# A change to a kernel

A Trainium2 kernel in Tile. Each change is traced through the code before it is run; then its result is given, and at the end why.

## The inputs

From the reference program:

~~~python
kernel_name = 'mk_conv_attn_hybrid_d4_conv_nchw256_e68af1'
~~~

The reference program's inputs, by name, type and shape:

~~~text
x: float32 [4, 256, 32, 32]
L0_conv_norm_g: float32 [256]
L0_conv_norm_b: float32 [256]
L0_conv_in_w: float32 [772, 256]
L0_conv_conv_w: float32 [512, 4]
L0_conv_conv_b: float32 [512]
L0_conv_dt_bias: float32 [4]
L0_conv_A_log: float32 [4]
L0_conv_Dp: float32 [4]
L0_conv_rms_w: float32 [256]
L0_conv_out_w: float32 [256, 256]
L0_conv_se1_w: float32 [64, 256]
L0_conv_se1_b: float32 [64]
L0_conv_se2_w: float32 [256, 64]
L0_conv_se2_b: float32 [256]
L1_conv_g_w: float32 [1, 256]
L1_conv_g_b: float32 [1]
L1_conv_theta_w: float32 [1, 256]
L1_conv_theta_b: float32 [1]
L1_conv_phi_w: float32 [1, 256]
L1_conv_phi_b: float32 [1]
L1_conv_w_w: float32 [256, 1]
L1_conv_w_b: float32 [256]
L1_conv_bn_gamma: float32 [256]
L1_conv_bn_beta: float32 [256]
L2_attn_Wq: float32 [256, 256]
L2_attn_bq: float32 [256]
L2_attn_Wk: float32 [256, 256]
L2_attn_bk: float32 [256]
L2_attn_Wv: float32 [256, 256]
L2_attn_bv: float32 [256]
L2_ffn_Wg: float32 [256, 8]
L2_ffn_bg: float32 [8]
L2_ffn_W1: float32 [8, 256, 1024]
L2_ffn_b1: float32 [8, 1024]
L2_ffn_W2: float32 [8, 1024, 256]
L2_ffn_b2: float32 [8, 256]
L3_attn_W_qk: float32 [2, 256, 256]
L3_attn_b_qk: float32 [2, 256]
L3_attn_W_v: float32 [256, 256]
L3_attn_b_v: float32 [256]
L3_attn_gamma: float32 [256]
L3_attn_beta: float32 [256]
L3_ffn_U_i: float32 [256, 256]
L3_ffn_V_i: float32 [256, 256]
L3_ffn_b_i: float32 [256]
L3_ffn_U_f: float32 [256, 256]
L3_ffn_V_f: float32 [256, 256]
L3_ffn_b_f: float32 [256]
L3_ffn_U_c: float32 [256, 256]
L3_ffn_V_c: float32 [256, 256]
L3_ffn_b_c: float32 [256]
L3_ffn_U_o: float32 [256, 256]
L3_ffn_V_o: float32 [256, 256]
L3_ffn_b_o: float32 [256]
~~~

## The kernel

This version passes the check below. Parts that the changes do not touch are left out, as marked.

~~~python
from contextlib import ExitStack
from types import SimpleNamespace
import concourse.bass as bass
import concourse.tile as tile
from concourse import mybir
from concourse._compat import with_exitstack
from concourse.masks import make_identity, make_lower_triangular, make_upper_triangular
F32 = mybir.dt.float32
BF16 = mybir.dt.bfloat16
I32 = mybir.dt.int32
AF = mybir.ActivationFunctionType
ALU = mybir.AluOpType
# ... lines 13 to 15 left out
P = 128
B = 4
L = 1024
T = B * L
D = 256
C = D // P
W = 512
NBLK = T // W
BPI = L // W
NT = T // P
TPI = L // P
TPB = W // P
EPS = 1e-5
NH = 4
HD = 64
NXBC = 4
DCONV = 4
NSE = 64
E = 8
HID = 1024
NHC = HID // P
TW = 256
SUB = TW // P
NE = NT - TPI
EARLY = (2 * NE * P - E * (TW - 1)) // TW
TILES = (2 * T + E * (TW - 1)) // TW - EARLY
FIRM = 2 * T // TW + E // 2 - EARLY
G = 16
AWAY = 1024.0
NMOE = C * HID + NHC * D + NHC + D
NG = 3
# ... lines 47 to 53 stand in the diff
ROWS = {
    "dt_bias": 4, "A_log": 4, "Dp": 4, "g_b": 1, "theta_b": 1, "phi_b": 1,
    "bv": 256, "bg": 8, "b_v": 256, "b_lstm": 768,
}
NCOL = sum(COLS.values())
NROW = sum(ROWS.values())
IN_ORDER = {
    mybir.EngineType.PE, mybir.EngineType.DVE, mybir.EngineType.Activation, mybir.EngineType.Pool
}
NW = {"w_l0": 260 + 512 + 256 + 64, "w_l2": 768 + 8, "w_l3": 768, "w_u": 768, "w_v": 768}
ZDT = D + NH
def _bc(ap, axis, n):
    a = ap.unsqueeze(axis)
    shape = list(a.shape)
    shape[axis] = n
    return a.to_broadcast(shape)
def _setup(s):
# ... lines 71 to 73 left out
    rows = s.const.tile([P, NROW], F32, name="rows")
    nc.scalar.dma_start(rows, s.d["rows"].to_broadcast([P, NROW]))
    s.col, s.row = {}, {}
    for held, sizes, src in ((s.col, COLS, cols), (s.row, ROWS, rows)):
        at = 0
        for name, n in sizes.items():
            held[name] = src[:, at : at + n]
            at += n
    s.ident = s.const.tile([P, P], F32, name="ident")
    make_identity(nc, s.ident)
    s.upper = s.const.tile([P, P], F32, name="upper")
    make_upper_triangular(nc, s.upper, diag=True)
    s.lower = s.const.tile([P, P], F32, name="lower")
    make_lower_triangular(nc, s.lower, diag=False)
# ... lines 88 to 92 left out
    s.power = s.const.tile([P, TPI], F32, name="power")
# ... lines 94 to 96 left out
    s.acc = s.dram.tile([T + P, D], F32, name="acc")
    zero = s.const.tile([P, D + 2], F32, name="zero")
    nc.gpsimd.memset(zero, 0.0)
    for v in (s.xn, s.acc):
# ... lines 101 to 113 left out
def _normalise(s, pool, dst, src, mv):
    _scaled(s, dst, src, mv, _rstd(s, pool, mv))
# ... lines 116 to 121 left out
def _scaled(s, dst, src, mv, rstd):
    for j in range(dst.shape[1]):
        s.nc.vector.tensor_scalar(
            dst[:, j, :], src[:, j, :], mv[:, j, 0:1], rstd[:, j : j + 1],
            ALU.subtract, ALU.mult,
        )
def _turn(s, p, src, k):
    for j in range(src.shape[1]):
        s.nc.tensor.transpose(p[:, j, :], src[:, j, bass.ts(k, P)], s.ident)
def _layer0_and_1(s):
    nc, tc = s.nc, s.tc
    off = DCONV - 1
    with ExitStack() as ctx:
        keep = ctx.enter_context(tc.tile_pool(name="l0_keep", bufs=1))
        w = keep.tile([P, C, NW["w_l0"]], F32, name="w_l0")
# ... lines 137 to 150 stand in the diff
            zs=[keep.tile([P, TPI, D], F32, name=f"zs{b}") for b in range(B)],
            dtr=keep.tile([P, NT, NH], F32, name="dtr"),
            ss=keep.tile([P, NT], F32, name="ss"),
# ... lines 154 to 178 stand in the diff
        one = ctx.enter_context(tc.tile_pool(name="proj_one", bufs=1))
        pool = ctx.enter_context(tc.tile_pool(name="proj", bufs=2))
        ps = ctx.enter_context(tc.tile_pool(name="proj_ps", bufs=3, space=PSUM))
        turner = one.tile([P, C, 3 + P], F32, name="turner")
        for k in range(C):
# ... lines 184 to 189 stand in the diff
            x = pool.tile([P, C, W], F32, name="x", bufs=3)
            for k in range(C):
                nc.sync.dma_start(x[:, k, :], s.d["x"][b, k * P : (k + 1) * P, t0 : t0 + W])
            for j in range(TPB):
                n = i * TPB + j
                p = ps.tile([P, C, 3 + P], F32, name="p_x", bufs=2)
                for k in range(C):
                    nc.tensor.matmul(
                        p[:, k, :], x[:, k, bass.ts(j, P)], turner[:, k, :], start=True, stop=True
                    )
                nc.scalar.copy(s.rows[:, n, :].rearrange("p (k q) -> p k q", k=C), p[:, :, 3:])
                nc.vector.tensor_copy(v.of_x[:, n], p[:, :, :3])
            at = slice(i * TPB, (i + 1) * TPB)
            held[i] = _moments(s, pool, lambda j: s.rows[:, i * TPB + j, :], TPB)
            un = pool.tile([P, TPB, D], F32, name="un")
            _normalise(s, pool, un, s.rows[:, at, :], held[i])
            nc.gpsimd.tensor_add(s.rows[:, at, :], s.rows[:, at, :], _bc(v.beta, 1, TPB))
            held[i] = un
        def turn(i):
            u = pool.tile([P, C, W], F32, name="u")
            for k in range(C):
                p = ps.tile([P, W], F32, name="p_w", bufs=4)
                _turn(s, p.rearrange("p (j t) -> p j t", t=P), held[i], k)
                nc.scalar.activation(
                    u[:, k, :], p, AF.Identity,
                    bias=s.col["norm_b"][:, k : k + 1], scale=s.col["norm_g"][:, k : k + 1],
                )
            held[i] = u
        def project(i):
            u = held.pop(i)
            b, t0 = divmod(i * W, L)
            for j in range(TPB):
                n = t0 // P + j
                p = ps.tile([P, ZDT], F32, name="p_z", bufs=2)
                for k in range(C):
                    nc.tensor.matmul(
                        p, u[:, k, bass.ts(j, P)], v.w_zdt[:, k, :], start=k == 0, stop=k == C - 1
                    )
                nc.scalar.activation(v.zs[b][:, n, :], p[:, :D], AF.Silu)
                nc.vector.tensor_add(v.dtr[:, b * TPI + n, :], p[:, D:], s.row["dt_bias"])
            for m in range(NXBC):
                p = ps.tile([P, W], F32, name="p_w", bufs=4)
                for k in range(C):
                    nc.tensor.matmul(
                        p, v.w_xbc[:, k, bass.ts(m, P)], u[:, k, :], start=k == 0, stop=k == C - 1
                    )
# ... lines 236 to 253 stand in the diff
        for i in range(NBLK):
            if i + 2 < NBLK:
                load(i + 2)
            if i + 1 < NBLK:
                turn(i + 1)
# ... lines 259 to 266 stand in the diff
    dt = keep.tile(shape, F32, name="dt")
    a = keep.tile(shape, F32, name="a")
    head = keep.tile(shape, F32, name="head")
    total = keep.tile(shape, F32, name="total")
    tail = keep.tile(shape, F32, name="tail")
    e = pool.tile(shape, F32, name="e", bufs=1)
    nc.vector.scalar_tensor_tensor(e, dtr, -1.0, dtr, ALU.mult, ALU.max)
    nc.scalar.activation(e, e, AF.Exp, scale=-1.0)
    e1 = pool.tile(shape, F32, name="e1", bufs=1)
    nc.vector.tensor_scalar_add(e1, e, 1.0)
    num = pool.tile(shape, F32, name="num", bufs=1)
    nc.scalar.activation(num, e1, AF.Ln)
    none = pool.tile(shape, F32, name="none", bufs=1)
    nc.vector.tensor_single_scalar(none, e1, 1.0, ALU.is_equal)
    nc.vector.tensor_add(num, num, none)
    den = pool.tile(shape, F32, name="den", bufs=1)
    nc.vector.scalar_tensor_tensor(den, e1, -1.0, none, ALU.add, ALU.add)
    nc.vector.reciprocal(den, den)
    nc.vector.tensor_mul(num, num, den)
    nc.vector.tensor_mul(num, num, e)
    nc.vector.scalar_tensor_tensor(dt, dtr, 0.0, num, ALU.max, ALU.add)
    na = pool.tile([P, NH], F32, name="na")
    nc.scalar.activation(na, s.row["A_log"], AF.Exp)
    nc.vector.scalar_tensor_tensor(a, dt, -1.0, _bc(na, 1, NT), ALU.mult, ALU.mult)
    flat = a.rearrange("p n h -> p (n h)")
    for mat, dst in ((s.upper, head), (s.ones, total), (s.lower, tail)):
        p = ps.tile([P, ZDT], F32, name="p_z", bufs=2)[:, : NT * NH]
        nc.tensor.matmul(p, mat, flat, start=True, stop=True)
# ... lines 295 to 360 stand in the diff
        for j in range(TPB):
            n = i * TPB + j
            nc.vector.tensor_scalar_mul(diag[:, j, :], s.ident, rstd[:, n : n + 1])
        for k in range(C):
            p = small(P, W)
            for j in range(TPB):
                nc.tensor.matmul(
                    p[:, bass.ts(j, P)], v.zs[b][:, i * TPB + j, bass.ts(k, P)], diag[:, j, :],
                    start=True, stop=True,
                )
            nc.scalar.activation(
                yT[:, k, bass.ts(i, W)], p, AF.Identity, accum_out=part[:, k, i : i + 1]
# ... lines 373 to 416 stand in the diff
        pool = ctx.enter_context(tc.tile_pool(name="l1", bufs=1))
        ps = ctx.enter_context(tc.tile_pool(name="l1_ps", bufs=1, space=PSUM))
        def new(name, *shape):
            return pool.tile([P, *shape], F32, name=name)
        w2, wg = new("w2", C), new("wg", C)
        nc.gpsimd.tensor_mul(w2, s.col["w_w"], s.col["w_w"])
        nc.gpsimd.tensor_mul(wg, s.col["w_w"], s.col["bn_gamma"])
        all3 = new("all3", NT, 3)
        nc.vector.tensor_add(all3, v.of_x[:, :, 0, :], v.of_x[:, :, 1, :])
        nc.vector.tensor_add(all3, all3, v.of_y)
        g = new("g", NT)
        nc.vector.tensor_scalar(g, all3[:, :, 2], s.row["g_b"], 1.0 / L, ALU.add, ALU.mult)
        prod = new("prod", NT)
        nc.vector.scalar_tensor_tensor(
            prod, all3[:, :, 1], s.row["phi_b"], g, ALU.add, ALU.mult
        )
        dot = new("dot", B)
        nc.vector.tensor_reduce(dot, prod.rearrange("p (b n) -> p b n", b=B), AX.X, ALU.add)
# ... lines 435 to 437 left out
        nc.vector.scalar_tensor_tensor(
            y.rearrange("p (b n) -> p b n", b=B),
            all3[:, :, 0].rearrange("p (b n) -> p b n", b=B), s.row["theta_b"],
            _bc(dots, 2, TPI), ALU.add, ALU.mult,
        )
        def total(name, values):
            p = ps.tile([P, 1], F32, name=name)
            nc.tensor.matmul(p, s.ones, values, start=True, stop=True)
            mean = new(f"{name}_mean", 1)
            nc.vector.tensor_scalar_mul(mean, p, 1.0 / T)
            return mean
        part = new("part", 1)
        nc.vector.tensor_reduce(part, y, AX.X, ALU.add)
        mean = total("sum", part)
        nc.vector.tensor_scalar(y, y, mean, None, ALU.subtract)
        square = new("square", NT)
        part2 = new("part2", 1)
        nc.vector.scalar_tensor_tensor(square, y, 1.0, y, ALU.mult, ALU.mult, accum_out=part2)
        var = total("sum2", part2)
        scale = new("scale", C)
        nc.vector.tensor_scalar(scale, w2, var, EPS, ALU.mult, ALU.add)
        nc.gpsimd.tensor_tensor(scale, scale, s.power[:, :C], ALU.pow)
        nc.gpsimd.tensor_mul(scale, scale, wg)
        p = ps.tile([P, D], F32, name="p_row")
        for k in range(C):
            diag = new(f"diag{k}", P)
            nc.vector.tensor_scalar_mul(diag, s.ident, scale[:, k : k + 1])
            nc.tensor.matmul(p[:, bass.ts(k, P)], s.ones, diag, start=True, stop=True)
        s.l1_row = s.const.tile([P, D], F32, name="l1_row")
        nc.vector.tensor_copy(s.l1_row, p)
def _layer2_attention(s):
# ... lines 469 to 472 left out
    scale = D**-0.5
    own = s.choice = ExitStack()
    mine = own.enter_context(tc.tile_pool(name="choice", bufs=2))
    one = own.enter_context(tc.tile_pool(name="choice_ps", bufs=1, space=PSUM))
    with ExitStack() as ctx:
        keep = ctx.enter_context(tc.tile_pool(name="l2_keep", bufs=1))
        pool = ctx.enter_context(tc.tile_pool(name="l2", bufs=2))
        ps = ctx.enter_context(tc.tile_pool(name="l2_ps", bufs=2, space=PSUM))
        def wide():
            return ps.tile([P, W], F32, name="p_w", bufs=3)
        def slim():
            return wide()[:, :D]
        def single():
            return one.tile([P, W], F32, name="p_one")
        m_qk = keep.tile([P, C, D], F32, name="m_qk")
        b_qk = keep.tile([P, C], F32, name="b_qk")
        for m in range(C):
            p = slim()
            for k in range(C):
                nc.tensor.matmul(
                    p, wq[:, k, bass.ts(m, P)], wk[:, k, :], start=k == 0, stop=k == C - 1
                )
            nc.scalar.copy(m_qk[:, m, :], p)
            p = slim()
            for k in range(C):
                nc.tensor.matmul(
                    p[:, :1], wk[:, k, bass.ts(m, P)], s.col["bq"][:, k : k + 1],
# ... lines 500 to 502 left out
        def front(b):
            v = SimpleNamespace(
                u=pool.tile([P, C, L], F32, name="u"), q=pool.tile([P, C, L], F32, name="q"),
                v=pool.tile([P, TPI, D], F32, name="v"),
            )
            un = {}
            def norm(i, parts=1):
                n = b * TPI + i * TPB
                un[i] = pool.tile([P, TPB, D], F32, name="un")
                for lo in range(0, TPB, TPB // parts):
                    at = slice(lo, lo + TPB // parts)
                    mine = s.rows[:, n + at.start : n + at.stop, :]
                    for j in range(TPB // parts):
                        m = n + lo + j
                        nc.vector.scalar_tensor_tensor(
                            mine[:, j, :], s.l1_row, s.l1_y[:, m : m + 1], mine[:, j, :],
                            ALU.mult, ALU.add,
                        )
                    mv = _moments(s, pool, lambda j: mine[:, j, :], TPB // parts)
                    _normalise(s, pool, un[i][:, at, :], mine, mv)
            def turn(i):
                for k in range(C):
                    p = wide()
                    _turn(s, p.rearrange("p (j t) -> p j t", t=P), un[i], k)
                    dst = v.u[:, k, bass.ts(i, W)]
                    if k % 2:
                        nc.vector.tensor_copy(dst, p)
                    else:
                        nc.scalar.copy(dst, p)
            def query(i):
                for m in range(C):
                    p = wide()
                    for k in range(C):
                        nc.tensor.matmul(
                            p, m_qk[:, k, bass.ts(m, P)], v.u[:, k, bass.ts(i, W)],
# ... lines 538 to 556 left out
        def give(first, last, pool=mine, wide=wide):
# ... lines 558 to 562 left out
            held = {}
            def moments(lo, hi):
                mine = s.rows[:, lo:hi, :]
# ... lines 566 to 606 left out
        def scores(g):
# ... lines 608 to 620 left out
            total = pool.tile([P, 1], F32, name="total", bufs=4)
            nc.scalar.activation(
                pr, p.rearrange("p h w -> p (h w)"), AF.Exp, bias=top, scale=scale,
                accum_out=total,
# ... lines 625 to 627 left out
        def turned(pr):
            prT = pool.tile([P, TPI, P], F32, name="prT")
            for h in range(BPI):
# ... lines 631 to 635 left out
                dst = prT[:, h * TPB : (h + 1) * TPB, :].rearrange("p n t -> p (n t)")
# ... lines 637 to 654 left out
        now, before = scores(0), None
# ... lines 656 to 679 left out
        s.last = [lambda f=f: f() for f in give(NT - TPB, NT, wide=single)]
# ... lines 681 to 685 left out
        ps = ctx.enter_context(tc.tile_pool(name="moe_ps", bufs=2, space=PSUM))
# ... lines 687 to 743 left out
def _of_picks(s, pool, name, values, n):
    nc, v = s.nc, s.plan
    small = pool.tile([P, E], BF16, name=f"{name}_e")
    nc.vector.tensor_copy(small, values)
    mine = pool.tile([P, 2 * n, E], BF16, name="mine", bufs=1)
# ... lines 749 to 834 left out
def _table(s, pool, p_t, tab):
# ... lines 836 to 841 left out
    for g in range(2 * n // G):
# ... lines 843 to 847 left out
        right = pool.tile([P, G, 2, h], BF16, name="right")
# ... lines 849 to 863 left out
    row = pool.tile([P, h], F32, name="row", bufs=1)
# ... lines 865 to 874 left out
    v.before = pool.tile([P, NT + 1, E], F32, name="before")
# ... lines 876 to 885 left out
            ("rows", [tiles * SUB], I32), ("second", [tiles * SUB, 2], F32),
# ... lines 887 to 902 left out
def _fetch(s, pool):
# ... lines 904 to 915 left out
    def rows(tab, i):
# ... lines 917 to 924 left out
    f.weights, f.rows, f.at = weights, rows, at
# ... lines 926 to 931 left out
def _expert_tiles(s, pool, ps, tiles, aside=None):
# ... lines 933 to 944 left out
    for i, (tab, number) in enumerate(tiles):
        wt, mine = f.held.pop(0), f.got.pop(0)
# ... lines 947 to 966 left out
        for j in range(SUB):
# ... lines 968 to 974 left out
            tc.keep_in_program_order(
                nc.vector.scalar_tensor_tensor(
                    gate[:, :2], mine[j][:, D:], 1.0, tab.second[:, n, :], ALU.mult, ALU.mult,
                    accum_out=gate[:, 2:],
# ... lines 979 to 987 left out
def _layer3_attention(s):
# ... lines 989 to 991 left out
    with ExitStack() as ctx:
        u, a, lam, b_q = s.u, s.a, s.lam, s.b_q
        keep = ctx.enter_context(tc.tile_pool(name="l3_keep", bufs=1))
# ... lines 995 to 999 left out
        with ExitStack() as body:
            pool = body.enter_context(tc.tile_pool(name="l3", bufs=2))
            ps = body.enter_context(tc.tile_pool(name="l3_ps", bufs=2, space=PSUM))
            def front(b):
                un = pool.tile([P, TPI, D], F32, name="un")
                mine = s.rows[:, b * TPI : (b + 1) * TPI, :]
                for i in range(BPI):
# ... lines 1007 to 1011 left out
                    for k in range(C):
                        p = ps.tile([P, W], F32, name="p_w")
                        _turn(s, p.rearrange("p (j t) -> p j t", t=P), un[:, at, :], k)
                        dst = u[:, k, b * L + i * W : b * L + (i + 1) * W]
# ... lines 1016 to 1020 left out
                total = pool.tile([P, C], F32, name="total")
                for m in range(C):
# ... lines 1023 to 1032 left out
                    nc.scalar.activation(
                        key[:, m, :], p.rearrange("p i w -> p (i w)"), AF.Exp, bias=top,
                        accum_out=total[:, m : m + 1],
# ... lines 1036 to 1038 left out
            def back(b, un, key, total):
                kt = pool.tile([P, TPI, D], F32, name="kt")
                for n in range(0, TPI, 2):
# ... lines 1042 to 1047 left out
                    dst = kt[:, n : n + 2, :].rearrange("p n d -> p (n d)")
# ... lines 1049 to 1072 left out
            for _ in range(4):
                nc.tensor.matmul(p[:, :D], s.ident, s.rows[:, 0, :], start=True, stop=True)
            held = front(0)
            for b in range(B):
                after = front(b + 1) if b + 1 < B else None
                back(*held)
                held = after
        pool = ctx.enter_context(tc.tile_pool(name="l3_bn", bufs=2))
        ps = ctx.enter_context(tc.tile_pool(name="l3_bn_ps", bufs=2, space=PSUM))
        with tc.manual_schedule(engines=IN_ORDER):
            _layer3_first(s, pool, ps, bn, wq, wqT)
def _layer3_first(s, pool, ps, bn, wq, wqT):
# ... lines 1085 to 1087 left out
    for m in range(C):
        p = ps.tile([P, W], F32, name="p_w")
        for k in range(C):
            nc.tensor.matmul(
                p.rearrange("p (b t) -> p b t", b=B), wqT[:, k, bass.ts(m, P)],
# ... lines 1093 to 1095 left out
        nc.scalar.activation(
            q[:, m].rearrange("p b t -> p (b t)"), p, AF.Identity,
            bias=s.col["b_q"][:, m : m + 1],
        )
    p = ps.tile([P, W], F32, name="p_w")
    for _ in range(3):
        nc.tensor.matmul(p, s.ident, u[:, 0, :W], start=True, stop=True)
# ... lines 1103 to 1105 left out
    scale = pool.tile([P, C], F32, name="bn_scale", bufs=1)
    nc.gpsimd.tensor_scalar_add(scale, mv[:, :, 1], EPS)
    nc.gpsimd.tensor_tensor(scale, scale, s.power[:, :C], ALU.pow)
    nc.gpsimd.tensor_mul(scale, scale, s.col["gamma"])
    def matrices(b, ms):
        def mm(p):
            for i, m in enumerate(ms):
                for k in range(C):
                    nc.tensor.matmul(
                        p[:, bass.ts(i, D)], wq[:, k, bass.ts(m, P)], lam[:, k, b, :],
                        start=k == 0, stop=k == C - 1,
                    )
        def out(p):
            nc.scalar.copy(
# ... lines 1120 to 1123 left out
    def bias(b):
# ... lines 1125 to 1129 left out
        def out(p):
            nc.scalar.copy(s.bias[:, b, :], p[:, :D])
        return mm, out
    mine = s.rows.rearrange("p (b i) d -> p i b d", b=B)[:, 0]
# ... lines 1134 to 1143 left out
    def scaled(b):
        for m in range(C):
            v = lam[:, m, b, :]
            nc.vector.tensor_scalar(
                v, v, mv[:, m, 0:1], scale[:, m : m + 1], ALU.subtract, ALU.mult
            )
            nc.scalar.activation(v, v, AF.Identity, bias=s.col["beta"][:, m : m + 1])
    def added(b):
        nc.vector.tensor_add(mine[:, b, :], mine[:, b, :], p_u[b // 2][:, b % 2, :])
        stats = pool.tile([P, nc.vector.BN_STATS_DIM], F32, name="stats", bufs=4)
        nc.vector.bn_stats(stats, mine[:, b, :])
        nc.vector.bn_aggr(moments[:, b, :], stats)
    def normalised(first, last):
        at = slice(first, last)
        _normalise(s, pool, un[:, at, :], mine[:, at, :], moments[:, at, :])
    def turned(first, last):
        for k in range(C):
            for b in range(first, last):
                nc.tensor.transpose(p_t[k][:, bass.ts(b, P)], un[:, b, bass.ts(k, P)], s.ident)
# ... lines 1163 to 1178 left out
    p_t += [ps.tile([P, W], F32, name="p_w") for _ in range(C)]
    turned(0, B // 2)
    other()
    turned(B // 2, B)
    for k in range(C):
        dst = s.u3_first[:, k, :].rearrange("p (g b t) -> p b g t", b=B, t=SG)
        src = p_t[k].rearrange("p (b g t) -> p b g t", b=B, t=SG)
        if k % 2:
            nc.vector.tensor_copy(dst, src)
        else:
            nc.scalar.copy(dst, src)
    s.rest = [matrices(B - 1, list(range(C)))] + [bias(b) for b in range(B)]
def _lstm_constants(s, pool):
    nc = s.nc
    s.w_u, s.w_v = (pool.tile([P, C, NW[n]], F32, name=n) for n in ("w_u", "w_v"))
    for n, w in (("w_u", s.w_u), ("w_v", s.w_v)):
        nc.scalar.dma_start(w, s.d[n].rearrange("(k p) n -> p k n", p=P))
    for v in (s.w_u, s.w_v, s.row["b_lstm"].unsqueeze(1)):
        io = v.rearrange("p k (j g q) -> p (k j) g q", j=NJ, g=NG)[:, :, 1:, :]
        nc.vector.tensor_scalar_mul(io, io, 0.5)
    nc.vector.tensor_scalar_mul(s.w_v, s.w_v, 0.5)
    Q = NG * C * 32
    s.gate_bias = pool.tile([P, Q], F32, name="gate_bias")
    for j in range(NJ):
        at = slice(32 * j, 32 * (j + 1))
        nc.scalar.copy(s.gate_bias[at, :], s.row["b_lstm"][at, j * Q : (j + 1) * Q])
    s.top = pool.tile([P, P], F32, name="top_row")
    nc.vector.tensor_copy(s.top, s.ident[:, 0:1].to_broadcast([P, P]))
    s.pick = pool.tile([P, SG, NJ, 32], F32, name="pick")
    nc.gpsimd.memset(s.pick, 0.0)
    for t in range(SG):
        nc.vector.tensor_copy(
            s.pick[:, t, :, :B],
            s.ident.rearrange("p (j b t) -> p j b t", j=NJ, t=SG)[:, :, :, t],
        )
def _layer3_lstm(s):
    nc, tc = s.nc, s.tc
    w_u, w_v, bias, pick = s.w_u, s.w_v, s.gate_bias, s.pick
    S = C * B
    Q = NG * C * 32
    with ExitStack() as ctx:
        hp = ctx.enter_context(tc.tile_pool(name="lstm_h", bufs=1))
        pool = ctx.enter_context(tc.tile_pool(name="lstm", bufs=3))
        ps = ctx.enter_context(tc.tile_pool(name="lstm_ps", bufs=1, space=PSUM))
        hs = hp.tile([P, L, S], F32, name="hs")
        hv = hs.rearrange("p l (c b) -> p l c b", b=B)
        parts = [slice(g * C * 32, (g + 1) * C * 32) for g in range(NG)]
        pre = [
            [ps.tile([P, W], F32, name=f"pre{i}{g}")[:, : C * 32] for g in range(NG)]
# ... lines 1228 to 1234 left out
        def aside():
            return ps.tile([P, W], F32, name="p_a")
        u3 = {0: s.u3_first}
        def applied(i):
            u3[i] = pool.tile([P, C, W], F32, name="u3", bufs=2)
            by_group = u3[i].rearrange("p c (g b t) -> p c b g t", b=B, t=SG)
            steps = []
            for b in range(B):
                n = b * TPI + i
                v = SimpleNamespace()
                def product(h, k, b=b, n=n, v=v):
                    if h == 0 and k == 0:
                        v.p = ps.tile([P, W], F32, name="p_u")[:, :D]
                        v.mv = pool.tile([P, 2], F32, name="mv")
                        v.stats = pool.tile([P, C, nc.vector.BN_STATS_DIM], F32, name="stats")
                    nc.tensor.matmul(
                        v.p[:, bass.ts(h, P)], s.u[:, k, bass.ts(n, P)] if k < C else s.top,
                        s.a[:, k, b, bass.ts(h, P)] if k < C else s.bias[:, b, bass.ts(h, P)],
                        start=k == 0, stop=k == C,
                    )
                def add(h, n=n, v=v):
                    mine = s.rows[:, n, bass.ts(h, P)]
                    nc.vector.tensor_add(mine, mine, v.p[:, bass.ts(h, P)])
                def stats(h, n=n, v=v):
                    nc.vector.bn_stats(v.stats[:, h, :], s.rows[:, n, bass.ts(h, P)])
# ... lines 1260 to 1266 left out
                def norm(n=n, v=v):
                    v.un = pool.tile([P, D], F32, name="un")
                    nc.scalar.activation(
                        v.un, s.rows[:, n, :], AF.Identity, bias=v.mv[:, 0:1], scale=v.rstd
                    )
                def turn(k, v=v):
                    v.t = aside()[:, :P]
                    nc.tensor.transpose(v.t, v.un[:, bass.ts(k, P)], s.ident)
                def out(k, b=b, v=v):
                    nc.scalar.copy(
# ... lines 1277 to 1280 left out
                steps += [(None, None, f(g, h)) for g in (add, stats) for h in range(2)]
# ... lines 1282 to 1285 left out
        def inputs(i, now=False):
            xg[i] = pool.tile([P, Q], F32, name="xg", bufs=4)
            p = aside()[:, :Q]
            def mm(k):
                for j in range(NJ):
                    nc.tensor.matmul(
                        p[32 * j : 32 * (j + 1), :],
                        u3[i * SG // P][:, k, bass.ts(i % (P // SG), 32)],
                        w_u[:, k, j * Q : (j + 1) * Q], start=k == 0, stop=k == C - 1,
                    )
            def out():
                nc.scalar.copy(xg[i], p)
                nc.gpsimd.tensor_add(xg[i], xg[i], bias)
            if now:
                for k in range(C):
                    mm(k)
                nc.vector.tensor_add(xg[i], p, bias)
            return mm, out
        def residual(i):
            held = {}
            part = pool.tile([P, C, B, P], F32, name="part", bufs=2)
            def mm(c, b):
                held[c, b] = aside()[:, :P]
                nc.tensor.transpose(
                    held[c, b], s.rows[:, b * TPI + i, bass.ts(c, P)], s.ident
                )
            def out(c, b):
                nc.scalar.copy(part[:, c, b, :], held[c, b])
            def store(c, b, last):
                dst, h = part[:, c, b, :], hv[:, bass.ts(i, P), c, b]
                if last:
                    nc.vector.scalar_tensor_tensor(dst, h, 0.5, dst, ALU.mult, ALU.add)
                else:
                    half = pool.tile([P, P], F32, name="half")
                    nc.gpsimd.tensor_scalar_mul(half, h, 0.5)
                    nc.gpsimd.tensor_add(dst, dst, half)
                nc.sync.dma_start(s.out[b, c * P : (c + 1) * P, bass.ts(i, P)], part[:, c, b, :])
# ... lines 1323 to 1335 left out
        def begun():
            held = {}
# ... lines 1338 to 1348 left out
        for t in range(L):
# ... lines 1350 to 1359 left out
            elif i + 2 < L // SG and r in (1, 2):
# ... lines 1361 to 1379 left out
            if t + 1 < L:
# ... lines 1381 to 1383 left out
            col = pool.tile([P, 2 * C, 32], F32, name="col")
            for g in range(2):
                nc.vector.transpose(
                    col[:, g * C : (g + 1) * C, :].rearrange("p n r -> p (n r)"), pre[t % 2][g]
                )
            nc.scalar.activation(
# ... lines 1390 to 1392 left out
                col[:, :, :B], AF.Tanh,
            )
            row = pool.tile([P, C * 32], F32, name="row")
            nc.scalar.activation(row, pre[t % 2][2], AF.Tanh)
            scan = pool.tile([P, 3 * S], F32, name="scan")
            nc.vector.tensor_tensor_scan(
                scan, z[:, 0 : 3 * S], z[:, 26 : 26 + 3 * S], 0.0, ALU.mult, ALU.add
# ... lines 1400 to 1402 left out
            nc.scalar.activation(tc_, cell, AF.Tanh)
# ... lines 1404 to 1406 left out
            nc.vector.transpose(gate.rearrange("p n r -> p (n r)"), row)
            h = hs[:, t, :]
            nc.vector.scalar_tensor_tensor(
                h.rearrange("p (k b) -> p k b", k=C), gate[:, :, :B], 1.0,
                tc_.rearrange("p (k b) -> p k b", k=C), ALU.add, ALU.mult,
            )
            if t + 1 < L:
                nc.vector.scalar_tensor_tensor(
                    tri[(t + 1) % 2][:, 28:52:3], h, 0.5, cell, ALU.mult, ALU.mult
# ... lines 1416 to 1420 left out
            if stores and (t % 8 == 0 or t + 1 == L):
                for f, c, b in stores if t + 1 == L else [stores.pop(0)]:
                    f(c, b, t + 1 == L)
@with_exitstack
def conv_attn_hybrid_kernel(ctx: ExitStack, tc: tile.TileContext, d: dict, out: bass.AP):
    s = SimpleNamespace(tc=tc, nc=tc.nc, d=d, out=out)
    s.const = ctx.enter_context(tc.tile_pool(name="const", bufs=1))
    s.dram = ctx.enter_context(tc.tile_pool(name="dram", bufs=1, space=DRAM))
    rows = ExitStack()
    pool = rows.enter_context(tc.tile_pool(name="rows", bufs=1, side="right"))
    s.rows = pool.tile([P, NT, D], F32, name="rows")
    _setup(s)
    _layer0_and_1(s)
    s.wpool = ctx.enter_context(tc.tile_pool(name="weights", bufs=1))
    with tc.tile_pool(name="plan", bufs=1) as plan, tc.tile_pool(name="moe_in", bufs=1) as first:
# ... lines 1436 to 1440 left out
        rows.close()
        lstm = ctx.enter_context(tc.tile_pool(name="lstm_const", bufs=1, side="right"))
        _layer2_experts(s, lambda: _lstm_constants(s, lstm))
    pool = ctx.enter_context(tc.tile_pool(name="rows", bufs=1))
    s.rows = pool.tile([P, NT, D], F32, name="rows")
    first = [slice(n, n + TPB // 2) for n in range(0, TPI, TPB // 2)]
    for at in first + [slice(n, n + TPB) for n in range(TPI, NT, TPB)]:
        tc.nc.sync.dma_start(
            s.rows[:, at, :],
            s.acc[at.start * P : at.stop * P, :].rearrange("(j p) d -> p j d", p=P),
        )
    with tc.tile_pool(name="l3_u", bufs=1) as pool:
        s.u = pool.tile([P, C, T], F32, name="u")
        s.a = pool.tile([P, C, B, D], F32, name="a")
        s.bias = pool.tile([P, B, D], F32, name="bias")
        s.lam = pool.tile([P, C, B, D], F32, name="lam")
        s.b_q = pool.tile([P, C, P], F32, name="b_q")
        s.u3_first = pool.tile([P, C, W], F32, name="u3_first")
        _layer3_attention(s)
        _layer3_lstm(s)
def _layout(inputs):
    import numpy as np
    i = {k: np.asarray(v) for k, v in inputs.items()}
    l0, l1, l2 = (
        {k[len(p) :]: v for k, v in i.items() if k.startswith(p)}
        for p in ("L0_conv_", "L1_conv_", "L2_attn_")
    )
    moe, l3, lstm = (
        {k[len(p) :]: v for k, v in i.items() if k.startswith(p)}
        for p in ("L2_ffn_", "L3_attn_", "L3_ffn_")
    )
    def chunks(v):
        return v.reshape(-1, P).T
    def gates(name):
        v = np.stack([lstm[f"{name}_{g}"].reshape(-1, C, NJ, 32) for g in ("c", "i", "o")])
        return v.transpose(1, 3, 0, 2, 4).reshape(v.shape[1], -1)
    se1_b = np.zeros((P, 1), l0["se1_b"].dtype)
    se1_b[:NSE, 0] = l0["se1_b"]
    cols = {
# ... lines 1480 to 1485 stand in the diff
    }
    rows = {
        **{k: l0[k] for k in ("dt_bias", "A_log", "Dp")},
        **{k: l1[k] for k in ("g_b", "theta_b", "phi_b")},
        "bv": l2["bv"], "bg": moe["bg"], "b_v": l3["b_v"],
        "b_lstm": gates("b")[0],
    }
    in_w = l0["in_w"].T
    arrays = {
        "x": i["x"].reshape(B, D, L),
        "cols": np.concatenate([cols[k] for k in COLS], 1),
        "rows": np.concatenate([rows[k] for k in ROWS])[None],
        "w_l0": np.concatenate(
            [in_w[:, :D], in_w[:, D + 512 :], in_w[:, D : D + 512], l0["out_w"].T, l0["se1_w"].T], 1
# ... lines 1500 to 1506 stand in the diff
            [
                moe["W1"].reshape(E, C, P, HID).transpose(0, 2, 1, 3).reshape(E * P, -1),
                moe["W2"].reshape(E, NHC, P, D).transpose(0, 2, 1, 3).reshape(E * P, -1),
                moe["b1"].reshape(E, NHC, P).transpose(0, 2, 1).reshape(E * P, -1),
                np.repeat(moe["b2"], P, axis=0),
            ],
            1,
        ),
        "w_l3": np.concatenate([l3["W_qk"][0].T, l3["W_qk"][1], l3["W_v"]], 1),
        "w_q": l3["W_qk"][0],
        "w_u": gates("U"),
        "w_v": gates("V"),
    }
    return {k: np.ascontiguousarray(v) for k, v in arrays.items()}
def kernel(**inputs):
# ... lines 1522 to 1530 left out
    out = nc.dram_tensor("out_0_dram", (B, D, L), F32, kind="ExternalOutput").ap()
# ... lines 1532 to 1534 left out
    return r.results[0]["out_0_dram"].reshape(B, D, 32, 32)
~~~

## The check

Each version is built for the chip and then run in the instruction-level simulator with its race detector on. The run must end, and the outputs must be finite and agree with the reference within bounds. A version can fail by a data race, a semaphore race, a deadlock, NaN or inf, wrong values, a read of memory that it has not written, or a refusal by the build. The simulator fills memory that was never written with NaN and refuses most reads of bytes that still belong to an earlier tile. Tile gives a tile its slot at its first write; tiles of one tag take their slots in the order in which the code first writes them, while other ready work may be reordered; a deadlock over slots is found when the kernel is built.

## Change 1, to the kernel above

~~~diff
--- before.py
+++ after.py
@@ -47,7 +47,7 @@
 NJ = 4
 SG = 8
 COLS = {
-    "norm_g": 2, "norm_b": 2, "conv_w": 16, "conv_b": 4, "rms_w": 2, "se1_b": 1,
+    "norm_g": 2, "norm_b": 2, "conv_w": 16, "conv_b": 4, "rms_w": 2, "se1_b": 1, "se2_b": 2,
     "g_w": 2, "theta_w": 2, "phi_w": 2, "w_w": 2, "bn_gamma": 2,
     "bq": 2, "b_q": 2, "gamma": 2, "beta": 2,
 }
@@ -137,14 +137,16 @@
         nc.scalar.dma_start(w, s.d["w_l0"].rearrange("(k p) n -> p k n", p=P))
         se2 = keep.tile([NSE, D], F32, name="se2")
         nc.scalar.dma_start(se2, s.d["w_se2"])
-        wide = keep.tile([P, 5, D], F32, name="wide")
+        wide = keep.tile([P, 2, D], F32, name="wide")
         nc.scalar.dma_start(
-            wide.rearrange("p i d -> p (i d)"), s.d["wide"].to_broadcast([P, 5 * D])
+            wide.rearrange("p i d -> p (i d)"), s.d["wide"].to_broadcast([P, 2 * D])
         )
         v = SimpleNamespace(
             w_zdt=w[:, :, :ZDT], w_xbc=w[:, :, ZDT : ZDT + 512], w_out=w[:, :, 772:1028],
             w_se1=w[:, :, 1028:1092], se2=se2, se2_b=wide[:, 0, :], beta=wide[:, 1, :],
-            three=wide[:, 2:, :],
+            out_t=keep.tile([P, C, D], F32, name="out_t"),
+            w_in=keep.tile([P, C, NSE], F32, name="w_in"),
+            three=keep.tile([P, C, 3], F32, name="three"),
             of_x=keep.tile([P, NT, C, 3], F32, name="of_x"),
             of_y=keep.tile([P, NT, 3], F32, name="of_y"),
             xbc=[keep.tile([P, NXBC, off + L], F32, name=f"xbc{b}") for b in range(B)],
@@ -154,25 +156,33 @@
         )
         for x in v.xbc:
             nc.gpsimd.memset(x[:, :, :off], 0.0)
-        for k in range(C):
-            nc.vector.tensor_scalar_mul(
-                v.w_out[:, k, :], v.w_out[:, k, :], s.col["rms_w"][:, k : k + 1]
-            )
-        _project(s, v, keep)
-        v.dt, v.decay, v.total, v.tail = v.decays
-        with ExitStack() as body:
+        with tc.tile_pool(name="conv", bufs=2, side="right") as conv, ExitStack() as body:
+            _project(s, v, keep, conv)
+            v.dt, v.decay, v.total, v.tail = v.decays
             pools = SimpleNamespace(
                 scan=body.enter_context(tc.tile_pool(name="ssm", bufs=2)),
                 out=body.enter_context(tc.tile_pool(name="out", bufs=2)),
                 ps=body.enter_context(tc.tile_pool(name="ssm_ps", bufs=2, space=PSUM)),
             )
+            held = {}
             for b in range(B):
-                _scan(s, v, pools, b)
-                if b > 0:
-                    _out(s, v, pools, b - 1)
-            _out(s, v, pools, B - 1)
+                for c in range(TPI):
+                    _scan(s, v, pools, b, c)
+                    if b == 0 and c % 2 == 0:
+                        _convolve_last(s, v, pools, conv, c // 2)
+                    if b == 0 and c == TPI - 1:
+                        _out_weights(s, v, pools)
+                    if b > 0 and c == 1:
+                        held = _attention(s, v, pools, b - 1)
+                    if b > 0 and c > 1:
+                        _out(s, v, pools, b - 1, c - 2, held, "p_o")
+            last = _attention(s, v, pools, B - 1)
+            for j in range(TPI - 2, TPI):
+                _out(s, v, pools, B - 2, j, held, "ptr")
+            for j in range(TPI):
+                _out(s, v, pools, B - 1, j, last, "ptr")
         _layer1(s, v)
-def _project(s, v, keep):
+def _project(s, v, keep, conv):
     nc, tc = s.nc, s.tc
     off = DCONV - 1
     with ExitStack() as ctx:
@@ -184,6 +194,8 @@
             nc.vector.tensor_copy(turner[:, k, 3:], s.ident)
             for j, name in enumerate(("theta_w", "phi_w", "g_w")):
                 nc.vector.tensor_copy(turner[:, k, j : j + 1], s.col[name][:, k : k + 1])
+        for j, name in enumerate(("theta_w", "phi_w", "g_w")):
+            nc.gpsimd.tensor_copy(v.three[:, :, j], s.col[name])
         held = {}
         def load(i):
             b, t0 = divmod(i * W, L)
@@ -236,18 +248,8 @@
                 nc.scalar.copy(v.xbc[b][:, m, off + t0 : off + t0 + W], p)
         def convolve(b):
             for m in range(NXBC):
-                x = v.xbc[b][:, m, :]
-                acc = pool.tile([P, L], F32, name="acc")
-                tap = s.col["conv_w"][:, m * DCONV : (m + 1) * DCONV]
-                nc.scalar.activation(
-                    acc, x[:, off:], AF.Identity,
-                    bias=s.col["conv_b"][:, m : m + 1], scale=tap[:, off:],
-                )
-                for j in range(off):
-                    nc.vector.scalar_tensor_tensor(
-                        acc, x[:, j : j + L], tap[:, j : j + 1], acc, ALU.mult, ALU.add
-                    )
-                nc.scalar.activation(x[:, off:], acc, AF.Silu)
+                acc = _convolution(s, v, conv, b, m, s.col["conv_w"], s.col["conv_b"])
+                nc.scalar.activation(v.xbc[b][:, m, off:], acc, AF.Silu)
         load(0)
         load(1)
         turn(0)
@@ -259,8 +261,33 @@
             project(i)
             if i == NBLK - 1:
                 v.decays = _decays(s, keep, pool, ps, v.dtr)
-            if i % BPI == BPI - 1:
+            if i % BPI == BPI - 1 and i + 1 < NBLK:
                 convolve(i // BPI)
+def _convolution(s, v, conv, b, m, w, bias):
+    nc = s.nc
+    off = DCONV - 1
+    x = v.xbc[b][:, m, :]
+    acc = conv.tile([P, L], F32, name="acc")
+    tap = w[:, m * DCONV : (m + 1) * DCONV]
+    nc.scalar.activation(
+        acc, x[:, off:], AF.Identity, bias=bias[:, m : m + 1], scale=tap[:, off:]
+    )
+    for j in range(off):
+        nc.vector.scalar_tensor_tensor(
+            acc, x[:, j : j + L], tap[:, j : j + 1], acc, ALU.mult, ALU.add
+        )
+    return acc
+def _convolve_last(s, v, pools, conv, m):
+    nc = s.nc
+    if m == 0:
+        v.half_w = pools.out.tile([P, NXBC * DCONV], F32, name="half_w", bufs=1)
+        v.half_b = pools.out.tile([P, NXBC], F32, name="half_b", bufs=1)
+        nc.gpsimd.tensor_scalar_mul(v.half_w, s.col["conv_w"], 0.5)
+        nc.gpsimd.tensor_scalar_mul(v.half_b, s.col["conv_b"], 0.5)
+    acc = _convolution(s, v, conv, B - 1, m, v.half_w, v.half_b)
+    dst = v.xbc[B - 1][:, m, DCONV - 1 :]
+    nc.scalar.activation(dst, acc, AF.Tanh)
+    nc.vector.scalar_tensor_tensor(dst, dst, 1.0, acc, ALU.add, ALU.mult)
 def _decays(s, keep, pool, ps, dtr):
     nc, tc = s.nc, s.tc
     shape = [P, NT, NH]
@@ -295,66 +322,86 @@
         nc.scalar.activation(dst.rearrange("p n h -> p (n h)"), p, AF.Exp)
     nc.vector.tensor_mul(tail, tail, dt)
     return dt, (a, head), total, tail
-def _scan(s, v, pools, b):
+def _scan(s, v, pools, b, c):
     nc, pool, ps = s.nc, pools.scan, pools.ps
     (a, head), xbc, zs = v.decay, v.xbc[b], v.zs[b]
     off = DCONV - 1
-    state = pool.tile([P, NH, HD], F32, name="state")
-    for c in range(TPI):
-        n = b * TPI + c
-        t = slice(off + c * P, off + (c + 1) * P)
-        bT, cT = xbc[:, 2, t], xbc[:, 3, t]
-        ptr = ps.tile([P, 4, P], F32, name="ptr")
-        for m in range(3):
-            nc.tensor.transpose(ptr[:, m, :], xbc[:, m, t], s.ident)
-        nc.tensor.matmul(ptr[:, 3, :], bT, cT, start=True, stop=True)
-        xb = pool.tile([P, 3, P], F32, name="xb")
-        nc.scalar.copy(xb, ptr[:, :3, :])
-        gm = pool.tile([P, P], F32, name="gm")
-        nc.vector.tensor_mul(gm, ptr[:, 3, :], s.upper)
-        xh = xb[:, :2, :].rearrange("p c (h d) -> p (c h) d", d=HD)
-        au = pool.tile([P, NH, P], F32, name="au")
-        for h in range(NH):
-            nc.scalar.mul(au[:, h, :], s.upper, a[:, n, h : h + 1])
-        pd = ps.tile([P, NH, P], F32, name="pd", bufs=1)
-        nc.tensor.matmul(pd, s.lower, au, start=True, stop=True)
-        m_h = pool.tile([P, NH, P], F32, name="m_h")
-        nc.scalar.activation(m_h, pd, AF.Exp)
-        nc.vector.tensor_mul(m_h, m_h, _bc(gm, 1, NH))
-        xdt = pool.tile([P, NH, HD], F32, name="xdt")
-        nc.gpsimd.tensor_mul(xdt, xh, _bc(v.dt[:, n, :], 2, HD))
-        py = ps.tile([P, NH, HD], F32, name="py", bufs=1)
-        for h in range(NH):
-            nc.tensor.matmul(py[:, h, :], m_h[:, h, :], xdt[:, h, :], start=True, stop=True)
-        y = pool.tile([P, NH, HD], F32, name="y")
-        nc.gpsimd.tensor_mul(y, xh, _bc(s.row["Dp"], 2, HD))
-        nc.vector.tensor_add(y, y, py)
-        xw = pool.tile([P, NH, HD], F32, name="xw")
-        nc.gpsimd.tensor_mul(xw, xh, _bc(v.tail[:, n, :], 2, HD))
-        pst = ps.tile([P, 2, NH, HD], F32, name="pst")
+    if c == 0:
+        v.state = pool.tile([P, NH, HD], F32, name="state")
+    state = v.state
+    n = b * TPI + c
+    t = slice(off + c * P, off + (c + 1) * P)
+    bT, cT = xbc[:, 2, t], xbc[:, 3, t]
+    ptr = ps.tile([P, 4, P], F32, name="ptr")
+    for m in range(3):
+        nc.tensor.transpose(ptr[:, m, :], xbc[:, m, t], s.ident)
+    nc.tensor.matmul(ptr[:, 3, :], bT, cT, start=True, stop=True)
+    xb = pool.tile([P, 3, P], F32, name="xb")
+    nc.scalar.copy(xb, ptr[:, :3, :])
+    gm = pool.tile([P, P], F32, name="gm")
+    nc.vector.tensor_mul(gm, ptr[:, 3, :], s.upper)
+    xh = xb[:, :2, :].rearrange("p c (h d) -> p (c h) d", d=HD)
+    au = pool.tile([P, NH, P], F32, name="au")
+    for h in range(NH):
+        nc.scalar.mul(au[:, h, :], s.upper, a[:, n, h : h + 1])
+    pd = ps.tile([P, NH, P], F32, name="pd", bufs=1)
+    nc.tensor.matmul(pd, s.lower, au, start=True, stop=True)
+    m_h = pool.tile([P, NH, P], F32, name="m_h")
+    nc.scalar.activation(m_h, pd, AF.Exp)
+    nc.vector.tensor_mul(m_h, m_h, _bc(gm, 1, NH))
+    xdt = pool.tile([P, NH, HD], F32, name="xdt")
+    nc.gpsimd.tensor_mul(xdt, xh, _bc(v.dt[:, n, :], 2, HD))
+    py = ps.tile([P, NH, HD], F32, name="py", bufs=1)
+    for h in range(NH):
+        nc.tensor.matmul(py[:, h, :], m_h[:, h, :], xdt[:, h, :], start=True, stop=True)
+    y = pool.tile([P, NH, HD], F32, name="y")
+    nc.gpsimd.tensor_mul(y, xh, _bc(s.row["Dp"], 2, HD))
+    nc.vector.tensor_add(y, y, py)
+    xw = pool.tile([P, NH, HD], F32, name="xw")
+    nc.gpsimd.tensor_mul(xw, xh, _bc(v.tail[:, n, :], 2, HD))
+    pst = ps.tile([P, 2, NH, HD], F32, name="pst")
+    if c > 0:
+        nc.tensor.matmul(pst[:, 0], cT, state, start=True, stop=True)
+        y_in = pool.tile([P, NH, HD], F32, name="y_in")
+        nc.vector.tensor_mul(y_in, pst[:, 0], _bc(head[:, n, :], 2, HD))
+        nc.vector.tensor_add(y, y, y_in)
+    if c < TPI - 1:
+        nc.tensor.matmul(pst[:, 1], xb[:, 2, :], xw, start=True, stop=True)
         if c > 0:
-            nc.tensor.matmul(pst[:, 0], cT, state, start=True, stop=True)
-            y_in = pool.tile([P, NH, HD], F32, name="y_in")
-            nc.vector.tensor_mul(y_in, pst[:, 0], _bc(head[:, n, :], 2, HD))
-            nc.vector.tensor_add(y, y, y_in)
-        if c < TPI - 1:
-            nc.tensor.matmul(pst[:, 1], xb[:, 2, :], xw, start=True, stop=True)
-            if c > 0:
-                nc.vector.tensor_mul(state, state, _bc(v.total[:, n, :], 2, HD))
-                nc.vector.tensor_add(state, state, pst[:, 1])
-            else:
-                nc.vector.tensor_copy(state, pst[:, 1])
-        nc.vector.tensor_mul(zs[:, c, :], zs[:, c, :], y.rearrange("p h d -> p (h d)"))
-        sq = pool.tile([P, D], F32, name="sq")
-        nc.scalar.activation(sq, zs[:, c, :], AF.Square, accum_out=v.ss[:, n : n + 1])
-def _out(s, v, pools, b):
+            nc.vector.tensor_mul(state, state, _bc(v.total[:, n, :], 2, HD))
+            nc.vector.tensor_add(state, state, pst[:, 1])
+        else:
+            nc.vector.tensor_copy(state, pst[:, 1])
+    nc.vector.tensor_mul(zs[:, c, :], zs[:, c, :], y.rearrange("p h d -> p (h d)"))
+    sq = pool.tile([P, D], F32, name="sq")
+    nc.scalar.activation(sq, zs[:, c, :], AF.Square, accum_out=v.ss[:, n : n + 1])
+def _out_weights(s, v, pools):
+    nc, pool, ps = s.nc, pools.out, pools.ps
+    for k in range(C):
+        nc.vector.tensor_scalar_mul(
+            v.w_out[:, k, :], v.w_out[:, k, :], s.col["rms_w"][:, k : k + 1]
+        )
+    for m in range(C):
+        p = ps.tile([P, W], F32, name="p_o")
+        for k in range(C):
+            nc.tensor.transpose(p[:, bass.ts(k, P)], v.w_out[:, k, bass.ts(m, P)], s.ident)
+        nc.scalar.copy(v.out_t[:, m, :], p[:, :D])
+    p = ps.tile([P, W], F32, name="p_o")
+    for m in range(C):
+        for k in range(C):
+            nc.tensor.matmul(
+                p[:, bass.ts(m, NSE)], v.out_t[:, k, bass.ts(m, P)], v.w_se1[:, k, :],
+                start=k == 0, stop=k == C - 1,
+            )
+    nc.scalar.copy(v.w_in.rearrange("p m n -> p (m n)"), p[:, : C * NSE])
+def _attention(s, v, pools, b):
     nc, pool, ps = s.nc, pools.out, pools.ps
     def small(*shape):
         return ps.tile([P, W], F32, name="p_o")[: shape[0], : shape[1]]
     rstd = pool.tile([P, TPI], F32, name="rstd")
     nc.gpsimd.tensor_scalar(rstd, v.ss[:, bass.ts(b, TPI)], 1.0 / D, EPS, ALU.mult, ALU.add)
     nc.gpsimd.tensor_tensor(rstd, rstd, s.power, ALU.pow)
-    yT = pool.tile([P, C, L], F32, name="yT", bufs=1)
+    yT = v.xbc[b][:, :C, DCONV - 1 :]
     part = pool.tile([P, C, BPI], F32, name="part")
     for i in range(BPI):
         diag = pool.tile([P, TPB, P], F32, name="diag")
@@ -373,44 +420,46 @@
             )
     pooled = pool.tile([P, C], F32, name="pooled")
     nc.vector.tensor_reduce(pooled, part, AX.X, ALU.add)
-    p = small(P, C)
+    p = small(NSE, 1)
+    for k in range(C):
+        nc.tensor.matmul(p, v.w_in[:, k, :], pooled[:, k : k + 1], start=k == 0, stop=k == C - 1)
+    hdn = pool.tile([NSE, P], F32, name="hdn")
+    nc.scalar.activation(
+        hdn, p.to_broadcast([NSE, P]), AF.Relu, bias=s.col["se1_b"][:NSE], scale=1.0 / L
+    )
+    p = small(P, D + C)
+    nc.tensor.matmul(p[:, :D], hdn, v.se2, start=True, stop=True)
+    for k in range(C):
+        nc.tensor.matmul(
+            p[:, D + k : D + k + 1], v.se2[:, bass.ts(k, P)], hdn[:, :1], start=True, stop=True
+        )
+    att = pool.tile([P, D + C], F32, name="att")
+    nc.vector.tensor_add(att[:, :D], p[:, :D], v.se2_b)
+    nc.vector.tensor_add(att[:, D:], p[:, D:], s.col["se2_b"])
+    nc.scalar.activation(att, att, AF.Tanh, scale=0.5)
+    nc.vector.tensor_scalar(att, att, 0.5, 0.5, ALU.mult, ALU.add)
+    mine = pool.tile([P, C, 3], F32, name="mine")
+    nc.vector.tensor_mul(mine, v.three, _bc(att[:, D:], 2, 3))
+    p = small(P, C * 3)
     for m in range(C):
         for k in range(C):
             nc.tensor.matmul(
-                p[:, m : m + 1], v.w_out[:, k, bass.ts(m, P)], pooled[:, k : k + 1],
+                p[:, 3 * m : 3 * (m + 1)], v.out_t[:, k, bass.ts(m, P)], mine[:, k, :],
                 start=k == 0, stop=k == C - 1,
             )
-    mean = pool.tile([P, C], F32, name="mean")
-    nc.vector.tensor_scalar_mul(mean, p, 1.0 / L)
-    p = small(NSE, 1)
+    w = pool.tile([P, C, D + 3], F32, name="w_att")
+    nc.vector.tensor_mul(w[:, :, :D], v.w_out, _bc(att[:, :D], 1, C))
+    nc.scalar.copy(w[:, :, D:], p.rearrange("p (m i) -> p m i", i=3))
+    return yT, w
+def _out(s, v, pools, b, j, held, tag):
+    nc = s.nc
+    yT, w = held
+    n = b * TPI + j
+    p = pools.ps.tile([P, W], F32, name="p_y", tag=tag)[:, : D + 3]
     for k in range(C):
-        nc.tensor.matmul(p, v.w_se1[:, k, :], mean[:, k : k + 1], start=k == 0, stop=k == C - 1)
-    hdn = pool.tile([NSE, P], F32, name="hdn")
-    nc.scalar.activation(hdn, p.to_broadcast([NSE, P]), AF.Relu, bias=s.col["se1_b"][:NSE])
-    p = small(P, D)
-    nc.tensor.matmul(p, hdn, v.se2, start=True, stop=True)
-    att = pool.tile([P, D], F32, name="att")
-    nc.vector.tensor_add(att, p, v.se2_b)
-    nc.scalar.activation(att, att, AF.Tanh, scale=0.5)
-    nc.vector.tensor_scalar(att, att, 0.5, 0.5, ALU.mult, ALU.add)
-    w = pool.tile([P, C, D + 3], F32, name="w_att")
-    nc.vector.tensor_mul(w[:, :, :D], v.w_out, _bc(att, 1, C))
-    for k in range(C):
-        for j in range(3):
-            junk = pool.tile([P, D], F32, name="junk")
-            nc.vector.scalar_tensor_tensor(
-                junk, w[:, k, :D], 1.0, v.three[:, j, :], ALU.mult, ALU.mult,
-                accum_out=w[:, k, D + j : D + j + 1],
-            )
-    for j in range(TPI):
-        n = b * TPI + j
-        p = small(P, D + 3)
-        for k in range(C):
-            nc.tensor.matmul(
-                p, yT[:, k, bass.ts(j, P)], w[:, k, :], start=k == 0, stop=k == C - 1
-            )
-        nc.vector.tensor_add(s.rows[:, n, :], s.rows[:, n, :], p[:, :D])
-        nc.scalar.copy(v.of_y[:, n, :], p[:, D:])
+        nc.tensor.matmul(p, yT[:, k, bass.ts(j, P)], w[:, k, :], start=k == 0, stop=k == C - 1)
+    nc.vector.tensor_add(s.rows[:, n, :], s.rows[:, n, :], p[:, :D])
+    nc.scalar.copy(v.of_y[:, n, :], p[:, D:])
 def _layer1(s, v):
     nc, tc = s.nc, s.tc
     with ExitStack() as ctx:
@@ -1480,6 +1529,7 @@
         **{k: chunks(l0[k]) for k in ("norm_g", "norm_b", "conv_b", "rms_w")},
         "conv_w": l0["conv_w"].reshape(NXBC, P, DCONV).transpose(1, 0, 2).reshape(P, -1),
         "se1_b": se1_b,
+        "se2_b": chunks(l0["se2_b"]),
         **{k: chunks(l1[k]) for k in ("g_w", "theta_w", "phi_w", "w_w", "bn_gamma")},
         "bq": chunks(l2["bq"]), "b_q": chunks(l3["b_qk"][0]),
         **{k: chunks(l3[k]) for k in ("gamma", "beta")},
@@ -1500,7 +1550,7 @@
         ),
         "w_se2": l0["se2_w"].T,
         "wide": np.concatenate(
-            [l0["se2_b"]] + [l1[k].reshape(-1) for k in ("bn_beta", "theta_w", "phi_w", "g_w")]
+            [l0["se2_b"], l1["bn_beta"]]
         )[None],
         "w_l2": np.concatenate([l2["Wq"], l2["Wk"], l2["Wv"].T, moe["Wg"]], 1),
         "moe": np.concatenate(
~~~

### Trace

**1. Hunks in order.**
- `COLS` gains `"se2_b": 2`.
- `_layer0_and_1`: `wide` goes from 5 rows to 2. `out_t`, `w_in` and `three` become tiles of `keep`. A right-side pool `conv` is added. The scan loop is now per chunk, with `_convolve_last`, `_out_weights`, `_attention` and `_out` interleaved.
- `_project`: fills `v.three` on GpSimd. `convolve` now covers images 0 to 2 only.
- `_convolution` and `_convolve_last`: tag `acc`, tiles `half_w` and `half_b`.
- `_scan`: handles one chunk, with `v.state` carried between calls.
- `_out_weights`: writes `w_out`, `out_t` and `w_in`, and uses bank tag `p_o`.
- `_attention`: `yT` now lies in `v.xbc[b]`, and tiles `hdn`, `att`, `mine` and `w_att` are used.
- `_out`: one row tile per call, PSUM tag `p_o` or `ptr`.
- `_layout`: adds `se2_b` and makes `wide` shorter.

**2. Columns and the wide row.** Does `cols` match `COLS`? The concatenation is `[cols[k] for k in COLS]`. `cols` now holds `"se2_b": chunks(l0["se2_b"])`, which is [128, 2]. `wide` holds 256 + 256 values against `to_broadcast([P, 2 * D])`. Both agree.

**3. SBUF space.** `keep` loses 3·256·4 = 3072 bytes and gains 2048 + 512 + 24 = 2584. `conv` holds two slots of 4096 bytes. During projection it replaces the `acc` that stood in `proj`. During the scans it adds 8192 bytes, while the old `yT` (8192) and `junk` (2 × 1024) go. By these numbers the total does not grow, so no full sum is needed.

**4. PSUM banks.** In `ssm_ps`: `ptr` 2, `pd` 1, `py` 1, `pst` 2 and `p_o` 2, which is 8 banks. `p_y` uses `tag=tag` with shape [P, W], one bank, so it shares the slots of `p_o` or `ptr`. The total remains 8.

**5. The last image's convolution.** For b=0, `c % 2 == 0` gives m = 0, 1, 2, 3 at c = 0, 2, 4, 6. `half_w` and `half_b` are written at m=0 and kept on `v`, each in a one-slot tag used once. `acc` is half the pre-activation x, so `(tanh(x/2) + 1) * x/2` is silu(x). Its raw input `v.xbc[3]` was written by `project(6)` and `project(7)`. The tap reads finish before the Tanh writes `dst`, through the dependency on `acc`. The first scan of b=3 comes later. This part is sound.

**6. Derived weights.** `_out_weights` runs at b=0, c=7, and the first `_attention` runs at b=1, c=1. `out_t[:, m, :]` gets two transposes, in column ranges 0:128 and 128:256, so it holds the output channel on the partition and the input channel along the row. In `w_in`, lhsT is [outch k, inch m] and rhs is `w_se1[:, k, :]`, [outch, 64]. The result is [inch, 64] in columns 64m. The groups m=0 and m=1 share a bank but run one after the other. The Trainium skill's PSUM page says that `first_mm` clears bits and not data, so the finished group survives. The same holds for `p[:, D + k : D + k + 1]` beside `p[:, :D]`, and for the three-column groups.

**7. Attention operands.** `hdn` applies scale 1/L to the pooled sum, which stands in for `mean`. `mine = v.three * att[:, D:]` has the output channel on the partition. `three` is written in full by three GpSimd copies of [P, 2] from SBUF. All PSUM readers here are VectorE or ScalarE, each with one PSUM tensor input. No illegal operand appears.

**8. `yT` inside `xbc`.** `_attention(b-1)` writes chunks 0 and 1 of `v.xbc[b-1]`, columns 3 onward, length 1024. All eight scan chunks of image b-1 have been issued by then, and Tile orders the write after their reads. `v.xbc[3]` is overwritten only by `_attention(B - 1)`, after the loop. This closes too.

**9. Is every row tile put out?** TPI is 1024 // 128 = 8 and B is 4. The lines are `if b > 0 and c == 1: held = _attention(s, v, pools, b - 1)` and `if b > 0 and c > 1: _out(s, v, pools, b - 1, c - 2, held, "p_o")`.
- b=0: no `_out`.
- b=1: c=2..7 gives image 0, j = 0..5.
- b=2: c=0 does nothing for output. c=1 replaces `held` with image 1's pair. c=2..7 gives image 1, j = 0..5.
- b=3: c=1 replaces `held` with image 2's pair. c=2..7 gives image 2, j = 0..5.
- After the loop: `for j in range(TPI - 2, TPI): _out(s, v, pools, B - 2, j, held, "ptr")` gives image 2, j = 6 and 7. Then image 3 gets j = 0..7.

The calls number 6 + 6 + 8 + 8 = 28, against NT = 32. Image 0's j = 6, 7 and image 1's j = 6, 7 have no call, so n = 6, 7, 14 and 15 are missing. The whole loop is printed, and no left-out line stands inside it.

**10. What those calls would write.** `_out` ends with `nc.vector.tensor_add(s.rows[:, n, :], ...)` and `nc.scalar.copy(v.of_y[:, n, :], p[:, D:])`. `of_y=keep.tile([P, NT, 3], F32, name="of_y")` has no memset in the printed code, and that copy is its only writer there. `v.of_y[:, 6:8]` and `v.of_y[:, 14:16]` are therefore never written.

**11. The first reader.** `_layer1` executes `nc.vector.tensor_add(all3, all3, v.of_y)` over all 32 tiles. It reads 4 × 3 floats per partition that hold only the fill. The `keep` pool opens after `const` on the left side, so most likely no earlier tile owned these bytes, and the read yields NaN. `g`, `prod` and `dot` for images 0 and 1 then carry it, and `total("sum", part)` spreads it to every row. The unwritten read comes before any such spread. The missing additions to `s.rows` would also be wrong values, but they are met later.

**12. Slots and lifetimes elsewhere.** `w_att` has two slots. Image 3's write takes image 1's slot, whose last reader was image 1's j=5, already issued. The late `p_y` tiles under `ptr` follow the last scan's `ptr` tile in code order. `v.state` has two slots and is first written once per image, at c=0. No cycle over slots is found.

**13. Weighing.** Space, banks, operand rules and slot order all close. The certain fault is step 9: four row tiles are skipped on every schedule, so the `tensor_add` in `_layer1` reads parts of `of_y` that nothing wrote. NaN is the consequence of that same read and would be the alternative label. The forecast is a read of never-written memory.

Verdict before the run: it reads memory that it has not written, or goes out of bounds (chance of passing: 3 in 100).

### Result

The version read memory that it had not written, or went out of bounds.

~~~text
RuntimeError: Attempt to read data for sbuf tensor of_y_114 (id: 23) accessed memory that's partially uninitialized
~~~

## Trying a fix

Step 9 found it: the message names `of_y`, whose tiles n = 6, 7, 14 and 15 get no `_out` call before `_layer1` reads them. A repair must supply those calls before `held` is replaced, hence at c = 0 and 1, ahead of `_attention`.

~~~diff
--- before.py
+++ after.py
@@ -173,4 +173,6 @@
                     if b == 0 and c == TPI - 1:
                         _out_weights(s, v, pools)
+                    if b > 1 and c < 2:
+                        _out(s, v, pools, b - 2, TPI - 2 + c, held, "p_o")
                     if b > 0 and c == 1:
                         held = _attention(s, v, pools, b - 1)
~~~

The four added calls bring the count from 28 to 32, each tile once, so `of_y` and the additions to `s.rows` are complete. The calls reuse tag `p_o` and add no space. Each precedes the `_attention` that replaces `held`, and the two `w_att` slots still rotate after their last readers. The remaining risk is a wrong value that the unwritten read hid, or a left-out scheduling rule; both look small. Chance of passing: 88 in 100.

The patched version passed the check.

The run confirms that the four missing calls were the whole obstacle to passing, in the simulator only; the patched version was not run on a chip. The patch cures the fault, since `of_y` and `s.rows` now receive the skipped work. The interleaving stays; the last two row tiles of images 0 and 1 are put out during the first two chunks of images 2 and 3. The try's "must" is too strict: both calls could also stand at `c = 0`, or the older pair could be kept under another name until its last two calls.

## Why change 1 failed

The check's text decides the case: a read of memory that the version has not written fails. Before the change `_out` took a whole image and ran `for j in range(TPI)` itself, and it was called once for each image, so no tile could be skipped.

A chip would be harmed too (not run). By the code, the sum would take whatever those bytes hold, and four tiles of `s.rows` would lack their layer 0 output.

The trace in hindsight. The forecast was right. Step 9 decided it by running the loop for each image and comparing the calls with the tiles; steps 10 and 11 followed the gap to its reader. One sentence of step 8 is too wide: "`v.xbc[3]` is overwritten only by `_attention(B - 1)`" holds for the `yT` write alone, since `_convolve_last` also writes it during b=0, as step 5 says; the closing stands. Step 11 guessed that "most likely no earlier tile owned these bytes"; the message's "partially uninitialized" fits this. Its "the read yields NaN" did not come about: the message shows that the read itself was refused, so no NaN was carried or spread. The second fault that step 11 named, the missing additions to `s.rows`, has the same cause and is absent from the patched version. The pass of the patched version also supports the closings on PSUM banks, slots, `yT` inside `xbc` and the last image's convolution, in the simulator only.

To carry over. When a loop over all tiles is spread over another loop's iterations with an offset such as `c - 2`, list the index pairs for every outer trip, count the leftovers of each, and check that the pairs cover the whole range that the later reader takes.
